# A change to a kernel

A Trainium2 kernel in raw Bass for eight cores. Each change is traced through the code before it is run; then its result is given, and at the end why.

## The inputs

From the reference program:

~~~python
kernel_name = 'mk_hybrid_d2_jaxref_1024_d737d4'
~~~

The reference program's inputs, by name, type and shape, before any split over the cores:

~~~text
L0_attn_a_x: float32 [8, 2048, 1024]
L0_attn_a_W_qkv: float32 [3072, 1024]
L0_attn_a_W_out: float32 [1024, 1024]
L0_attn_a_b_out: float32 [1024]
L0_attn_b_W_q: float32 [1024, 1024]
L0_attn_b_W_k: float32 [1024, 1024]
L0_attn_b_W_v: float32 [1024, 1024]
L0_attn_b_W_o: float32 [1024, 1024]
L0_attn_b_k_lod1: float32 [64, 2048]
L0_attn_b_v_lod1: float32 [64, 2048]
L0_attn_b_k_lod2: float32 [64, 2048]
L0_attn_b_v_lod2: float32 [64, 2048]
L0_ffn_w12: float32 [8, 2048, 1024]
L0_ffn_w3: float32 [8, 1024, 1024]
L0_ffn_shared_w1: float32 [4096, 1024]
L0_ffn_shared_w2: float32 [4096, 1024]
L0_ffn_shared_w3: float32 [1024, 4096]
L0_ffn_router_w: float32 [8, 1024]
L0_ffn_expert_bias: float32 [8]
L1_attn_a_W_DQ: float32 [1024, 32]
L1_attn_a_b_DQ: float32 [32]
L1_attn_a_W_UQ: float32 [32, 1024]
L1_attn_a_b_UQ: float32 [1024]
L1_attn_a_W_DKV: float32 [1024, 32]
L1_attn_a_b_DKV: float32 [32]
L1_attn_a_W_UK: float32 [32, 1024]
L1_attn_a_b_UK: float32 [1024]
L1_attn_a_W_UV: float32 [32, 1024]
L1_attn_a_b_UV: float32 [1024]
L1_attn_a_W_QR: float32 [32, 256]
L1_attn_a_b_QR: float32 [256]
L1_attn_a_W_KR: float32 [1024, 32]
L1_attn_a_b_KR: float32 [32]
L1_attn_a_W_O: float32 [1024, 1024]
L1_attn_a_b_O: float32 [1024]
L1_attn_b_Wq_w: float32 [1024, 1024]
L1_attn_b_Wq_b: float32 [1024]
L1_attn_b_Wk_w: float32 [1024, 1024]
L1_attn_b_Wk_b: float32 [1024]
L1_attn_b_Wv_w: float32 [1024, 1024]
L1_attn_b_Wv_b: float32 [1024]
L1_attn_b_Wo_w: float32 [1024, 1024]
L1_attn_b_Wo_b: float32 [1024]
L1_ffn_ln_gamma: float32 [1024]
L1_ffn_ln_beta: float32 [1024]
L1_ffn_mu: float32 [1024, 16, 16]
L1_ffn_scale: float32 [1]
L1_ffn_w1: float32 [16, 1024, 256]
L1_ffn_b1: float32 [16, 256]
L1_ffn_w2: float32 [16, 256, 1024]
L1_ffn_b2: float32 [16, 1024]
~~~

## The kernel

This version passes the check below. Parts that the changes do not touch are left out, as marked.

~~~python
import numpy as np
import ml_dtypes
from contextlib import ExitStack, contextmanager
import concourse.bass as bass
import concourse.mybir as mybir
from concourse.bass_utils import run_bass_kernel_spmd
F32 = mybir.dt.float32
BF16 = mybir.dt.bfloat16
AF = mybir.ActivationFunctionType
ALU = mybir.AluOpType
AX = mybir.AxisListType
BF = ml_dtypes.bfloat16
D = 1024
N = 2048
NT = N // 128
# ... lines 16 to 19 left out
MT = 39
ENGINES = ("tensor", "vector", "scalar", "gpsimd", "sync")
ALL_STEPS = ("l0a", "moe", "l0b", "moe", "l1a", "smoe", "l1b", "smoe")
def _f(a):
    return np.ascontiguousarray(np.asarray(a), dtype=np.float32)
# ... lines 25 to 27 left out
def prep_weights(I):
    W = {}
# ... lines 30 to 39 left out
    for u in range(4):
        for half in range(2):
            part = w12[:, 1024 * half + 256 * u:1024 * half + 256 * (u + 1), :]
            wu[u, :, :, :, 256 * half:256 * (half + 1)] = part.reshape(
                8, 256, 8, 128).transpose(0, 3, 2, 1)
    for v in range(2):
        part = w3[:, 512 * v:512 * (v + 1), :]
# ... lines 47 to 49 left out
    W["moe_sw12_p"] = _f(s12.reshape(2, 32, 128, 8, 128).transpose(1, 4, 3, 0, 2).reshape(
        32, 128, 8, 256))
    W["moe_sw3_p"] = _f(np.asarray(I["L0_ffn_shared_w3"]).T.reshape(
        8, 4, 128, 1024).transpose(0, 2, 1, 3))
    W["moe_router_p"] = _part(np.asarray(I["L0_ffn_router_w"]).T)
# ... lines 55 to 61 stand in the diff
    W["m_pcol"] = _f(np.stack([ar, 4096 * (1 - keep)], 1))
    W["moe_ebias_row"] = _f(np.asarray(I["L0_ffn_expert_bias"]).reshape(1, 8))
    for k in "qk":
        w = np.asarray(I["L0_attn_b_W_" + k]).T
        W[f"l0b_w{k}_p"] = _f(w.reshape(8, 128, 8, 128).transpose(2, 1, 0, 3))
    W["l0b_wv_p"] = _f(np.asarray(I["L0_attn_b_W_v"]).T.reshape(8, 128, 4, 256).transpose(
# ... lines 68 to 73 left out
    rr = np.arange(128)
# ... lines 75 to 146 left out
class P:
# ... lines 148 to 156 left out
    def sem(self, name):
        if name not in self.sems:
            self.sems[name] = self.es.enter_context(self.nc.semaphore(name))
            self.cnt[name] = 0
        return self.sems[name]
    def put(self, eng, fn, inc, wait):
        w = []
        for it in wait:
            if it is None:
                continue
            self.sem(it[0])
            if self.passed[eng].get(it[0], 0) >= it[1]:
                continue
            self.passed[eng][it[0]] = it[1]
            w = [x for x in w if x[0] != it[0]] + [it]
        tok = None
        if inc:
            self.sem(inc)
            self.cnt[inc] += 16 if inc.startswith("D") else 1
            tok = (inc, self.cnt[inc])
        self.q[eng].append((fn, inc, w))
        return tok
    def mm(self, fn, wait=(), inc=True):
        return self.put("tensor", fn, "pe" if inc else None, wait)
    def ve(self, fn, wait=()):
        return self.put("vector", fn, "dve", wait)
    def sc(self, fn, wait=()):
        return self.put("scalar", fn, "act", wait)
    def po(self, fn, wait=()):
        return self.put("gpsimd", fn, "gp", wait)
    def _emit(self, eng, fn, inc, wait):
# ... lines 188 to 193 left out
        return self.put(eng, fn, inc, w + list(wait or []))
    def t(self, fn, wait=None):
        return self._emit("tensor", fn, "pe", wait)
    def v(self, fn, wait=None):
        return self._emit("vector", fn, "dve", wait)
    def s(self, fn, wait=None):
        return self._emit("scalar", fn, "act", wait)
    def g(self, fn, wait=None):
        return self._emit("gpsimd", fn, "gp", wait)
    def dma(self, fn, wait=None, q="sync", sem=None):
        return self._emit(q, fn, sem or ("Dsy" if q == "sync" else "Dgp"), wait)
    def dwait(self, tok, eng=None):
# ... lines 206 to 214 left out
    def group(self, fns, wait=()):
        nn = len(fns)
        tok = None
        for i, fn in enumerate(fns):
            tok = self.mm(lambda e, fn=fn, i=i: fn(e, i == 0, i == nn - 1),
                          wait if i == 0 else (), inc=(i == nn - 1))
        return tok
# ... lines 222 to 259 left out
def _sbt(nc, name, shape, dt):
    _UNIQ[0] += 1
    return nc.sbuf_tensor(f"{name}_{_UNIQ[0]}", shape, dt)
# ... lines 263 to 265 left out
def make_ctx(nc, es, p, W, io_names):
    c = Ctx()
    c.nc, c.es, c.p, c.W = nc, es, p, W
    c.hbm = {}
    for name, arr in W.items():
        dt = BF16 if arr.dtype == BF else F32
        c.hbm[name] = nc.dram_tensor(name, list(arr.shape), dt, kind="ExternalInput").ap()
    for name, shape, kind in io_names:
        c.hbm[name] = nc.dram_tensor(name, shape, F32, kind=kind).ap()
# ... lines 275 to 281 left out
    c.ones_bf = sb("ones_bf", [128, 128], BF16)
# ... lines 283 to 285 left out
    c.tri = sb("tri", [128, 128], BF16)
# ... lines 287 to 293 left out
    tok = p.dma(lambda e: e.dma_start(
        out=c.tri[:], in_=c.hbm["mask_step"][:, STEP_OFF:STEP_OFF + 128]))
    for nm, dst in (("ident_bf", c.ident), ("ones_col_bf", c.ones_col_bf),
                    ("ones_row_bf", c.ones_row_bf)):
        tok = p.dma(lambda e, nm=nm, dst=dst: e.dma_start(out=dst[:], in_=c.hbm[nm]))
# ... lines 299 to 303 left out
        self.free = []
def ln_bufs(c, E, double=False, lend=None):
    L = Ctx()
    def new(name, n, d):
        return lend(n, d) if lend else E(_sbt(c.nc, name, [128, n], d))[:]
    L.nb = 2 if double else 4
    L.xb = [new(f"nxb{i}", 512, BF16) for i in range(L.nb)]
    L.sq = [new(f"nsq{i}", 512, BF16) for i in range(L.nb)]
    L.nx = 2 if double else 3
    L.xm = [new(f"nxm{i}", 512, F32) for i in range(L.nx)]
    L.mean = [new(f"nmean{i}", 512, F32) for i in range(2)]
    L.msq = new("nmsq", 512, F32)
    L.rs = new("nrs", 512, F32)
    L.double = double
    L.done = []
    return L
def ln_with(blocks, work, n):
    cur, due = iter(()), 0.0
    for nb in blocks:
        if nb is None:
            due += n / 8.0
            while due >= 1.0:
                next(cur, None)
                due -= 1.0
        else:
            for _ in cur:
                pass
            cur, due = work(nb), 0.0
    for _ in cur:
        pass
def ln_blocks(c, L, banks, ytok, gcol=None, bcol=None, gtok=()):
# ... lines 335 to 339 left out
        sl = slice(512 * nb, 512 * (nb + 1))
# ... lines 341 to 365 left out
        bsq.free = [var]
# ... lines 367 to 386 left out
    for _ in sums(0):
        yield None
    for nb in range(4):
        ahead = sums(nb + 1) if nb < 3 else iter(())
        ytok[nb] = []
        sl = slice(512 * nb, 512 * (nb + 1))
# ... lines 393 to 412 left out
        for _ in ahead:
            pass
        bsum.free = [ym]
        mean_f[nb % 2] = sb
        L.done = [sb, y, rs_t[nb], ym]
        yield nb
def load_wide(c, name, dst, col0, cols, sem, wait=()):
    src = c.hbm[name].rearrange("(i p) c -> p i c", p=128)
    tok = None
    for h in range(2):
        tok = c.p.put("gpsimd", lambda e, h=h: e.dma_start(
            out=dst[:, 4 * h:4 * h + 4, :], in_=src[:, 4 * h:4 * h + 4, col0:col0 + cols]),
            sem, wait)
# ... lines 426 to 428 left out
        self.banks = banks
# ... lines 430 to 442 left out
        b.free = free
# ... lines 444 to 447 left out
    def one(self, force=False):
# ... lines 449 to 471 left out
def emit_attn(c, cfg):
    p, nc = c.p, c.nc
    causal = cfg["causal"]
    scale = cfg["scale"]
    with scope(c) as ses:
        E = ses.enter_context
# ... lines 478 to 485 left out
        nb_t = E(_sbt(nc, "anbt", [128, 8], F32))
        nbias = [E(_sbt(nc, f"anb{i}", [128, 1], F32)) for i in range(2)]
        qa = [E(_sbt(nc, f"aqa{i}", [128, N], BF16)) for i in range(4)]
        ps = E(_pst(nc, "aps", [128, 8 * 512], F32))
        bank = [Bank(ps[:, 512 * i:512 * (i + 1)]) for i in range(8)]
# ... lines 491 to 498 left out
        def load_qk(pr, wait=()):
            w_t[pr] = [load_wide(c, cfg["w" + k], wqk[pr % 2][j], cfg[k + "off"] + 128 * pr,
                                 128, f"Dw{k}{pr % 2}", wait) for j, k in enumerate("qk")]
# ... lines 502 to 504 left out
        for j, nm in enumerate(("bq_col", "bk_col", "bout_col")):
# ... lines 506 to 510 left out
        ytok = {}
# ... lines 512 to 515 left out
        def nxt(banks):
            rot[0] += 1
            return banks[rot[0] % len(banks)]
# ... lines 519 to 533 left out
        def qk_block(pr, j, nb, b, wait=()):
# ... lines 535 to 544 left out
            if cfg.get("bq_col"):
                ev = p.ve(lambda e: e.tensor_scalar(
                    dst[:, sl], b.ap, bcols[:, 8 * j + pr:8 * j + pr + 1], s,
                    ALU.add, ALU.mult), [tok] + b_t + list(wait))
            else:
                ev = p.ve(lambda e: e.tensor_scalar_mul(dst[:, sl], b.ap, s),
                          [tok] + list(wait))
# ... lines 552 to 558 left out
        def square(pr, j, nb):
            src = (qa[pr] if j == 0 else kt_[pr % 2])[:, 512 * nb:512 * (nb + 1)]
            return p.ve(lambda e: e.tensor_mul(nb_sq[:], src, src),
                        [qk_t[(pr, j, nb)], nb_free[0]])
# ... lines 563 to 614 left out
        with scope(c) as les:
            L = ln_bufs(c, les.enter_context)
# ... lines 617 to 652 left out
        o_sb = E(_sbt(nc, "aosb", [128, 512], F32))
        s_sb = E(_sbt(nc, "assb", [128, 512], F32))
# ... lines 655 to 658 left out
        ob, sb_ = bank[4], bank[5]
        fl = Fill([bank[6], bank[7]])
        for _ in bound(0, n_last[0]):
# ... lines 662 to 699 left out
        fin = [None, None]
# ... lines 701 to 749 left out
        def weigh(t):
            pr, qb, kt, first, last = steps[t]
            if causal and kt >= 4 * qb:
                q0, pb, ex = lo(qb, kt), pt[t % 4], exps[t]
# ... lines 754 to 778 left out
def moe_hbm(c):
    nc = c.nc
# ... lines 781 to 787 stand in the diff
def moe_cast(c, n, wait=()):
    for _ in range(n):
# ... lines 790 to 793 left out
        rows = slice(128 * e8, 128 * e8 + 128)
        c.mw_t = c.p.put("gpsimd", lambda e, u=u, rows=rows: e.dma_start(
            out=c.mw[u][rows, :], in_=c.hbm["moe_u"][u, rows, :]), "Dmc", wait)
def emit_moe(c):
    p, nc = c.p, c.nc
    moe_cast(c, 48)
    off = bass.IndirectOffsetOnAxis
    with scope(c) as ses:
        E = ses.enter_context
        ring = [E(_sbt(nc, f"mrg{i}", [128, DC, 512], BF16)) for i in range(6)]
        sw12 = [E(_sbt(nc, f"msw{i}", [128, DC, 256], BF16)) for i in range(2)]
        sw3 = [E(_sbt(nc, f"msx{i}", [128, 4, 1024], BF16)) for i in range(2)]
# ... lines 806 to 819 stand in the diff
        def nxt(banks):
# ... lines 821 to 826 stand in the diff
                    out=sw12[k % 2][:], in_=c.hbm["moe_sw12_p"][k]), f"Dms{k % 2}", wait)
        def load_s3(u, wait=()):
# ... lines 829 to 832 left out
                    "Dmr", ())
        for k in range(2):
# ... lines 835 to 841 stand in the diff
        xe_free = [None]
        xe_t = {}
        x_add = {}
        ytok = {}
        sbk = [bank[0:3]]
        kk = [0]
        def shared12(u, cc, nb):
            k = 4 * u + cc
            w12 = sw12[k % 2]
            sl = slice(512 * nb, 512 * (nb + 1))
            b1, b2 = nxt(sbk[0]), nxt(sbk[0])
# ... lines 853 to 859 stand in the diff
            kk[0] += 1
            sv = p.sc(lambda e: e.activation(sil[r][:], b1.ap, AF.Silu), [m1, sil_free[r]])
            b1.free = [sv]
            xv = p.ve(lambda e: e.tensor_tensor(xe[cc][:, sl], b2.ap, sil[r][:], ALU.mult),
                      [m2, sv, xe_free[0]])
# ... lines 865 to 869 left out
        def shared():
            for u in range(8):
# ... lines 872 to 878 left out
                for nb in range(4):
                    sl = slice(512 * nb, 512 * (nb + 1))
                    for dc in range(DC):
                        b = nxt(sbk[0])
                        mm = p.group([lambda e, s0, s1, i=i, b=b, sl=sl, dc=dc, w3=w3: e.matmul(
# ... lines 884 to 889 stand in the diff
                        x_add[dc, nb] = ad
                        b.free = [ad]
# ... lines 892 to 894 left out
                load_s3(u + 2, [mm])
        sh = shared()
# ... lines 897 to 902 stand in the diff
            spare = [0]
            def lend(n, d):
# ... lines 905 to 909 left out
            L = ln_bufs(c, F, lend=lend)
            yst = [F(_sbt(nc, f"myst{i}", [128, 1024], BF16)) for i in range(2)]
            eb, iot, thr16, pcol = (f32("meb", [8]), f32("mio", [MT]), f32("mth", [NT]),
                                    f32("mpc", [2]))
# ... lines 914 to 934 stand in the diff
            def work(nb):
                yt = ytok[nb]
                for nt in range(4 * nb, 4 * nb + 4):
                    r_mm[0] = p.group([lambda e, s0, s1, i=i, nt=nt: e.matmul(
                        rb.ap[:, 8 * nt:8 * nt + 8], c.yT[i][:, 128 * nt:128 * (nt + 1)],
# ... lines 940 to 961 left out
            y_hbm = list(yst_t)
            c_t = []
            sbk[0] = bank[0:1] + bank[4:8]
            def choose():
                V = lambda fn, w=(): p.ve(fn, w)
                s1 = p.sc(lambda e: e.activation(
# ... lines 968 to 1031 left out
                b0 = V(lambda e: e.tensor_tensor(same[:, 1:MT], acc[:, 1:MT], acc[:, 0:MT - 1],
                                                 ALU.is_equal), [a, b0])
                b0 = V(lambda e: e.tensor_scalar(same[:], same[:], pcol[:, 1:2], None, ALU.mult),
                       [b0, cst])
                b0 = V(lambda e: e.scalar_tensor_tensor(same[:], acc[:], 128.0, same[:],
# ... lines 1037 to 1042 stand in the diff
                    cum[:], cum[:], st[:].unsqueeze(1).broadcast_to([128, NT, 8]), ALU.add), [a])
                a = V(lambda e: e.tensor_tensor(
                    cum[:].rearrange("p n x -> p (n x)"), cum[:].rearrange("p n x -> p (n x)"),
                    b1.ap[:, 0:128], ALU.add), [a])
                b1.free = [a]
                ca = a
# ... lines 1049 to 1116 stand in the diff
                b = nxt(bank)
                tv = b.ap.bitcast(BF16)
# ... lines 1119 to 1124 left out
                ev = p.ve(lambda e, tv=tv: e.tensor_copy(
# ... lines 1126 to 1134 left out
            for i in range(MT):
                for u in range(4):
# ... lines 1137 to 1141 left out
                    unit_free[k] = mm
                    load_unit(k + 6)
                    xt_free[i] = mm
                    r = u % 2
                    sv = p.sc(lambda e, r=r, b=b: e.activation(
# ... lines 1147 to 1153 stand in the diff
                    yield 8
                    if u == 1 and i + 1 < MT:
                        tok_turn(i + 1)
                        yield 2
                mm, ht_t[i] = turn(hg, hgT, hv, ht_free.get(i - 1))
# ... lines 1159 to 1177 left out
            r_done.extend(out_t + [unit_free[6 * MT - 1 - x] for x in range(6)])
        r_done = []
        gb = [[ring[a][:].rearrange("p i x -> p (i x)").bitcast(F32)[
# ... lines 1181 to 1201 stand in the diff
                both(nt + 1)
                for h in range(2):
                    b = nxt(bank)
# ... lines 1205 to 1223 left out
        share = (3072.0 - 640.0 - 480.0) / (MT * 54.0)
        for x in routed():
            n_rt += x
            while n_sh[0] - 640.0 < share * n_rt:
# ... lines 1228 to 1234 stand in the diff
        p.barall()
def emit_l0b(c):
    p, nc = c.p, c.nc
    SC = 1.0 / 8.0
    with scope(c) as ses:
        E = ses.enter_context
        qa = [E(_sbt(nc, f"bqa{i}", [128, N], BF16)) for i in range(8)]
# ... lines 1242 to 1258 left out
        nb_t = E(_sbt(nc, "bnbt", [128, 8], F32))
        nbias = [E(_sbt(nc, f"bnb{i}", [128, 2], F32)) for i in range(2)]
        ps = E(_pst(nc, "bps", [128, 8 * 512], F32))
        bank = [Bank(ps[:, 512 * i:512 * (i + 1)]) for i in range(8)]
        fb = [bank[2], bank[3]]
# ... lines 1264 to 1270 left out
        def load_qk(pr, wait=()):
# ... lines 1272 to 1274 left out
        def load_v(g, wait=()):
# ... lines 1276 to 1293 left out
        c_t = p.dma(lambda e: e.dma_start(out=eb2[:], in_=c.hbm["l0b_e128"]))
        ytok = {}
        rot = [0]
        def nxt(banks):
            rot[0] += 1
            return banks[rot[0] % len(banks)]
# ... lines 1300 to 1353 left out
        pair = [0]
        hs_free = [None]
        t1_free = [None]
        sq_free = [None]
# ... lines 1358 to 1460 left out
        first = project(0)
        with scope(c) as les:
            L = ln_bufs(c, les.enter_context)
# ... lines 1464 to 1481 left out
        o_sb = E(_sbt(nc, "bosb", [128, 512], F32))
        s_sb = E(_sbt(nc, "bssb", [128, 512], F32))
# ... lines 1484 to 1624 left out
        ob, sb_ = bank[4], bank[5]
        streams = []
        def add_stream(gen, first=False):
# ... lines 1628 to 1640 left out
        def one(force=False):
# ... lines 1642 to 1676 left out
        fin = [None]
# ... lines 1678 to 1707 left out
        def weigh(t):
# ... lines 1709 to 1716 left out
            elif kind == "edge":
                m, r, k = m_t[(pr, qb, j)]
                ex = p.ve(lambda e: e.scalar_tensor_tensor(
# ... lines 1720 to 1794 left out
def emit_l1a(c):
    p, nc = c.p, c.nc
    SC = float(1.0 / np.sqrt(160.0))
    with scope(c) as ses:
        E = ses.enter_context
        wc = E(_sbt(nc, "lwc", [128, DC, 96], BF16))
        bc = E(_sbt(nc, "lbc", [96, 1], F32))
        wuq = E(_sbt(nc, "lwuq", [33, 1024], BF16))
        wuk = E(_sbt(nc, "lwuk", [128, 8, 65], BF16))
        wqr = E(_sbt(nc, "lwqr", [33, 8, 65], BF16))
# ... lines 1805 to 1810 left out
        ka = E(_sbt(nc, "lka", [128, N], BF16))
        cq = E(_sbt(nc, "lcq", [33, N], BF16))
        vl = E(_sbt(nc, "lvl", [128, NT, 32], BF16))
        qc = [E(_sbt(nc, f"lqc{i}", [128, 512], BF16)) for i in range(2)]
        qa = [E(_sbt(nc, f"lqa{i}", [128, 4, 512], BF16)) for i in range(2)]
        pt = [E(_sbt(nc, f"lpt{i}", [128, 2, 512], BF16)) for i in range(4)]
        sqk = E(_sbt(nc, "lsqk", [65, 512], BF16))
        mxk = E(_sbt(nc, "lmxk", [128, 8], F32))
        mxq = E(_sbt(nc, "lmxq", [128, 8], F32))
        nbt = E(_sbt(nc, "lnbt", [128, 4], F32))
        nbias = [E(_sbt(nc, f"lnb{i}", [128, 1], F32)) for i in range(2)]
        o_sb = E(_sbt(nc, "losb", [128, 512], F32))
        s_sb = E(_sbt(nc, "lssb", [128, 512], F32))
        ol = [[E(_sbt(nc, f"lol{i}{j}", [128, 512], BF16)) for j in range(2)]
              for i in range(2)]
        ps = E(_pst(nc, "lps", [128, 8 * 512], F32))
        bank = [Bank(ps[:, 512 * i:512 * (i + 1)]) for i in range(8)]
        def cast_in(dst, name, sem):
            return p.put("gpsimd", lambda e: e.dma_start(out=dst, in_=c.hbm[name]), sem, ())
        wc_t = cast_in(wc[:], "l1a_wc", "Dl0")
        for d, n in ((wuq, "l1a_wuq_aug"), (wuk, "l1a_wuk_aug"), (wqr, "l1a_wqr_aug"),
                     (wuv, "l1a_wuvT"), (buv, "l1a_buv_col")):
            wq_t = cast_in(d[:], n, "Dl1")
# ... lines 1834 to 1836 left out
        z_t = p.po(lambda e: e.memset(ka[64:128, :], 0.0))
        for i in range(2):
            z_t = p.po(lambda e, i=i: e.memset(qa[i][64:128, :, :], 0.0))
        p.ve(lambda e: e.memset(ka[64:65, :], 1.0), [z_t])
        one_t = p.ve(lambda e: e.memset(cq[32:33, :], 1.0))
        rot = [0]
# ... lines 1843 to 1852 stand in the diff
            sq_free[0] = mm
            m = p.ve(lambda e: e.tensor_reduce(out, b.ap, AX.X, ALU.max), [mm])
            b.free = [m]
            return m
        k_t = {}
# ... lines 1858 to 1863 stand in the diff
            def latents(nb):
                sl = slice(512 * nb, 512 * (nb + 1))
                b = bank[nb % 2]
# ... lines 1867 to 1880 stand in the diff
                    tv = tb.ap.bitcast(BF16)[:, 0:32]
                    tr = p.mm(lambda e, tv=tv, kt=kt: e.transpose(
                        tv, ka[0:32, 128 * kt:128 * (kt + 1)], c.ident[0:32, 0:32]),
                        tb.free + [k_t[nb]])
# ... lines 1885 to 1941 stand in the diff
                    b = nxt(fb)
                    w = b.free + [wo_t, wq_t]
                    for j in range(4):
                        h = 4 * g + j
                        mm = p.mm(lambda e, h=h, j=j, h2=h2, b=b: e.matmul(
# ... lines 1947 to 1951 left out
                    ev = p.ve(lambda e, g=g, h2=h2, b=b: e.tensor_copy(
# ... lines 1953 to 1972 left out
        ol_free = {}
        def outproj(qb):
            sl = slice(512 * qb, 512 * (qb + 1))
            for oc in range(DC):
# ... lines 1977 to 1983 left out
                b.free = [p.ve(lambda e, oc=oc, b=b: e.scalar_tensor_tensor(
                    c.xT[oc][:, sl], b.ap, bout[:, oc:oc + 1], c.xT[oc][:, sl],
                    ALU.add, ALU.add), [mm])]
                ol_free[qb] = mm
                yield
        sps = [ps[:, 1024 * i:1024 * (i + 1)].rearrange("p (h x) -> p h x", h=2)
# ... lines 1990 to 1996 stand in the diff
            while n > 0 and fill:
                try:
                    next(fill[0])
# ... lines 2000 to 2005 left out
        fin = [None]
# ... lines 2007 to 2022 left out
        def av_step(t):
            u, kt = steps[t]
            first, last = kt == 0, kt == NT - 1
            for dst, b in ((0, ob), (1, sb_)):
                w = [exps[(t, 0)], exps[(t, 1)]] + v_t[-1:] + (b.free if first else [])
                for j in range(4):
                    pb = pt[(2 * t + j // 2) % 4]
                    lhs = vl[:, kt, :] if dst == 0 else c.ones_bf[:, 0:32]
                    mm = p.mm(lambda e, j=j, pb=pb, lhs=lhs, b=b: e.matmul(
                        b.ap[32 * j:32 * j + 32, :], lhs, pb[:, j % 2, :],
                        start=first, stop=last, tile_position=(0, 32 * j)),
                        w, inc=(dst == 1 and j == 3))
                    w = ()
            avs[t] = mm
# ... lines 2037 to 2047 stand in the diff
            u, kt = steps[t]
            if kt == 0 and u + 1 < 8:
                fill.append(prep(u + 1))
            if t == 0:
                fill.append(out_weights())
# ... lines 2053 to 2061 left out
def emit_smoe(c):
    p, nc = c.p, c.nc
    RING = 4
    with scope(c) as ses:
        E = ses.enter_context
# ... lines 2067 to 2077 left out
        mt = E(_sbt(nc, "smt", [128, NT], F32))
        zt = E(_sbt(nc, "szt", [128, NT], F32))
# ... lines 2080 to 2084 left out
        bank = [Bank(ps[:, 512 * i:512 * (i + 1)]) for i in range(8)]
# ... lines 2086 to 2101 left out
        def load_four(q, wait=()):
# ... lines 2103 to 2111 left out
        for nm, dst in (("sm_gamma_col", gcol[:]), ("sm_beta_col", bcol[:]),
                        ("sm_b1_p", b1[:])):
# ... lines 2114 to 2116 left out
        one_t = p.ve(lambda e: e.memset(one1[:], 1.0))
        rot = [0]
        def nxt(banks):
            rot[0] += 1
            return banks[rot[0] % len(banks)]
        work = bank[4:6]
        tsp = bank[6:8]
        with scope(c) as les:
            L = ln_bufs(c, les.enter_context, double=True)
# ... lines 2126 to 2370 left out
        for nb in range(4):
# ... lines 2372 to 2417 left out
        for nb in range(4):
# ... lines 2419 to 2436 left out
    _ = (inputs["L0_attn_b_v_lod1"], inputs["L0_attn_b_k_lod2"],
         inputs["L0_attn_b_v_lod2"])
    W = prep_weights(inputs)
# ... lines 2440 to 2450 left out
~~~

## The check

Each version is built for the chip and then run in the instruction-level simulator with its race detector on. The run must end, and the outputs must be finite and agree with the reference within bounds. A version can fail by a data race, a semaphore race, a deadlock, NaN or inf, wrong values, a read of memory that it has not written, or a refusal by the build. The simulator fills memory that was never written with NaN and refuses most reads of bytes that still belong to an earlier tile.

## Change 1, to the kernel above

~~~diff
--- before.py
+++ after.py
@@ -55,7 +55,7 @@
     ar = np.arange(128)
     W["m_ltri"] = (ar[:, None] < ar[None, :]).astype(BF)
     W["m_idf"] = np.eye(128, dtype=np.float32)
-    W["m_tokid"] = _f(ar[:, None] + 128 * np.arange(16)[None, :])
+    W["m_iop"] = _f(np.tile(ar, (128, 1)))
     W["m_iota"] = _f(np.tile(np.arange(MT), (128, 1)))
     W["m_thr"] = _f(np.tile(128 * np.arange(16), (128, 1)))
     keep = ar % 8 == ar // 16
@@ -781,7 +781,6 @@
     dt = lambda n, s, d: nc.dram_tensor(n, s, d, kind="Internal").ap()
     c.mw = [dt(f"mwbf{u}", [1024, 4096], BF16) for u in range(6)]
     c.ytok = dt("mytok", [N, 1024], BF16)
-    c.slots = dt("mslots", [MT * 128, 2], F32)
     c.mout = dt("mout", [MT * 128, 1024], F32)
     c.mw_n = 0
     c.mw_t = None
@@ -806,14 +805,12 @@
         rsl = E(_sbt(nc, "mrs", [128, DC, 8], BF16))
         tri = E(_sbt(nc, "mtri", [128, 128], BF16))
         idf = E(_sbt(nc, "midf", [128, 128], F32))
-        tokid = E(_sbt(nc, "mtid", [128, NT], F32))
-        slt = E(_sbt(nc, "mslt", [128, MT, 2], F32))
+        slt = E(_sbt(nc, "mslt", [128, MT], F32))
         xe = [E(_sbt(nc, f"mxe{i}", [128, N], BF16)) for i in range(4)]
         sil = [E(_sbt(nc, f"msil{i}", [128, 512], F32)) for i in range(2)]
         tokx = E(_sbt(nc, "mtokx", [128, MT], mybir.dt.uint32))
         widx = E(_sbt(nc, "mwidx", [128, MT], mybir.dt.uint32))
         posu = [E(_sbt(nc, f"mposu{i}", [128, NT], mybir.dt.uint32)) for i in range(2)]
-        pair = E(_sbt(nc, "mpair", [128, 2, NT, 2], F32))
         ps = E(_pst(nc, "mps", [128, 8 * 512], F32))
         bank = [Bank(ps[:, 512 * i:512 * (i + 1)]) for i in range(8)]
         rot = [0]
@@ -821,6 +818,7 @@
             rot[0] += 1
             return banks[rot[0] % len(banks)]
         s12_t, s3_t = {}, {}
+        last_mm = [None]
         def load_s12(k, wait=()):
             if k < 32:
                 s12_t[k] = p.put("gpsimd", lambda e: e.dma_start(
@@ -835,7 +833,7 @@
             load_s12(k)
         load_s3(0)
         load_s3(1)
-        for nm, dst in (("m_ltri", tri), ("m_idf", idf), ("m_tokid", tokid)):
+        for nm, dst in (("m_ltri", tri), ("m_idf", idf)):
             cst = p.put("sync", lambda e, nm=nm, dst=dst: e.dma_start(
                 out=dst[:], in_=c.hbm[nm]), "Dmq", ())
         sil_free = [None, None]
@@ -853,7 +851,7 @@
             m1 = p.group([lambda e, s0, s1, i=i: e.matmul(
                 b1.ap, w12[:, i, 0:128], c.yT[i][:, sl], start=s0, stop=s1)
                 for i in range(DC)], b1.free + [s12_t[k], ytok[nb][-1]])
-            m2 = p.group([lambda e, s0, s1, i=i: e.matmul(
+            last_mm[0] = m2 = p.group([lambda e, s0, s1, i=i: e.matmul(
                 b2.ap, w12[:, i, 128:256], c.yT[i][:, sl], start=s0, stop=s1)
                 for i in range(DC)], b2.free)
             r = kk[0] % 2
@@ -884,6 +882,7 @@
                             b.ap, w3[:, i, 128 * dc:128 * (dc + 1)], xe[i][:, sl],
                             start=s0, stop=s1) for i in range(4)],
                             b.free + [s3_t[u], xe_t[nb]])
+                        last_mm[0] = mm
                         ad = p.ve(lambda e, b=b, sl=sl, dc=dc: e.tensor_tensor(
                             c.xT[dc][:, sl], c.xT[dc][:, sl], b.ap, ALU.add),
                             [mm, x_add.get((dc, nb))])
@@ -897,6 +896,24 @@
         n_sh = [0.0]
         def go():
             n_sh[0] += next(sh, 0)
+        last_row = []
+        unit_t = {}
+        unit_free = {}
+        def load_unit(k, wait=()):
+            if k >= 6 * MT:
+                return
+            i, u = k // 6, k % 6
+            def fetch(e):
+                if not last_row:
+                    last_row.append(e.to_reg(1023))
+                return e.indirect_dma_start(
+                    ring[u][:].rearrange("p i x -> p (i x)"), None, c.mw[u],
+                    off(ap=widx[:, i:i + 1], axis=0), bounds_check=last_row[0],
+                    oob_is_err=False)
+            unit_t[k] = p.put("gpsimd", fetch, f"Dmu{u}",
+                              [unit_free.get(k - 6), c.mw_t] + list(wait))
+        tx_t = []
+        wi_ = []
         with scope(c) as les:
             F = les.enter_context
             f32 = lambda n, s: F(_sbt(nc, n, [128] + s, F32))
@@ -914,21 +931,21 @@
             same = f32("msame", [MT])
             sc, sl_, m8, gt, eq, pre, mk, pm, i0, i1, cum, tot = (
                 f32(f"mt{i}", [NT, 8]) for i in range(12))
-            room, q0 = f32("mrm", [NT]), f32("mq0", [NT])
+            room = f32("mrm", [NT])
+            pos, wgt, lo, tl, rk = ([f32(f"m{n}{k}", [NT]) for k in range(2)]
+                                    for n in ("pos", "wgt", "lo", "tl", "rk"))
+            part = [[F(_sbt(nc, f"mpt{k}{x}", [128, NT], BF16)) for x in range(3)]
+                    for k in range(2)]
+            iop, sum_ = f32("miop", [128]), f32("msum", [MT])
             cmp = f32("mcmp", [8, NT])
             ne, nt8, st = f32("mne", [8]), f32("mnt", [8]), f32("mst", [8])
             acc = f32("macc", [MT])
-            zero = f32("mzero", [2 * MT])
             mkb = F(_sbt(nc, "mmkb", [128, NT, 8], BF16))
             p.put("sync", lambda e: e.dma_start(
                 out=eb[:], in_=c.hbm["moe_ebias_row"].broadcast_to([128, 8])), "Dmq", ())
-            for nm, dst in (("m_iota", iot), ("m_thr", thr16), ("m_pcol", pcol)):
+            for nm, dst in (("m_iota", iot), ("m_thr", thr16), ("m_pcol", pcol), ("m_iop", iop)):
                 cst = p.put("sync", lambda e, nm=nm, dst=dst: e.dma_start(
                     out=dst[:], in_=c.hbm[nm]), "Dmq", ())
-            zt = p.po(lambda e: e.memset(zero[:], 0.0))
-            z_t = p.put("sync", lambda e: e.dma_start(
-                out=c.slots.rearrange("(p i) two -> p (i two)", p=128), in_=zero[:]),
-                "Dmz", [zt])
             yst_t = [None, None]
             rb = bank[3]
             r_mm = [None]
@@ -1037,6 +1054,7 @@
                                                         ALU.mult, ALU.add), [b0])
                 wi_t = V(lambda e: e.tensor_scalar(widx[:], same[:], pcol[:, 0:1], None, ALU.add),
                          [b0])
+                wi_.append(wi_t)
                 yield
                 a = V(lambda e: e.tensor_scalar_mul(st[:], st[:], 128.0), [wi_t])
                 a = V(lambda e: e.tensor_tensor(
@@ -1049,68 +1067,101 @@
                 for k, ik in ((0, i0), (1, i1)):
                     a = V(lambda e, ik=ik: e.tensor_tensor(pm[:], ik[:], cum[:], ALU.mult),
                           [ca, it, a])
-                    a = V(lambda e: e.tensor_reduce(q0[:], pm[:], AX.X, ALU.add), [a])
-                    pu = V(lambda e, k=k: e.tensor_copy(posu[k][:], q0[:]), [a])
-                    a = V(lambda e, ik=ik: e.tensor_tensor(pm[:], ik[:], sc[:], ALU.mult), [pu])
-                    a = V(lambda e, k=k: e.tensor_reduce(pair[:, k, :, 1], pm[:], AX.X, ALU.add),
-                          [a])
-                    a = V(lambda e, k=k: e.tensor_copy(pair[:, k, :, 0], tokid[:]), [a])
+                    a = V(lambda e, k=k: e.tensor_reduce(pos[k][:], pm[:], AX.X, ALU.add), [a])
+                    pt_.append(a)
+                    V(lambda e, k=k: e.tensor_copy(posu[k][:], pos[k][:]), [a])
+                    a = V(lambda e, ik=ik: e.tensor_tensor(pm[:], ik[:], sc[:], ALU.mult), [a])
+                    a = V(lambda e, k=k: e.tensor_reduce(wgt[k][:], pm[:], AX.X, ALU.add), [a])
+                    wt_.append(a)
                 yield
-                c_t.extend([a, s1, wi_t])
+                for k in range(2):
+                    one, rhs, val = hot[k], col[k], cols[k]
+                    a = V(lambda e, k=k: e.tensor_scalar(
+                        lo[k][:], pos[k][:], 1.0 / 128.0, -127.0 / 256.0, ALU.mult, ALU.add),
+                        [pt_[k]])
+                    a = V(lambda e, k=k: e.tensor_scalar_add(lo[k][:], lo[k][:], 12582912.0), [a])
+                    ti = V(lambda e, k=k: e.tensor_scalar_add(tl[k][:], lo[k][:], -12582912.0), [a])
+                    rr = V(lambda e, k=k: e.scalar_tensor_tensor(
+                        rk[k][:], tl[k][:], -128.0, pos[k][:], ALU.mult, ALU.add), [ti])
+                    o1 = V(lambda e, k=k, val=val: e.tensor_tensor(
+                        val, iot[:].unsqueeze(1).broadcast_to([128, NT, MT]),
+                        tl[k][:].unsqueeze(2).broadcast_to([128, NT, MT]), ALU.is_equal), [ti, cst])
+                    V(lambda e, k=k, one=one: e.tensor_tensor(
+                        one, iop[:].unsqueeze(1).broadcast_to([128, NT, 128]),
+                        rk[k][:].unsqueeze(2).broadcast_to([128, NT, 128]), ALU.is_equal), [rr])
+                    yield
+                    s0 = p.sc(lambda e, val=val, rhs=rhs: e.activation(
+                        rhs[:, :, 0, :], val, AF.Identity, scale=pcol[:, 0:1]), [o1])
+                    h0 = V(lambda e, k=k: e.tensor_copy(part[k][0][:], wgt[k][:]), [wt_[k]])
+                    h1 = V(lambda e, k=k: e.tensor_tensor(
+                        lo[k][:], wgt[k][:], part[k][0][:], ALU.subtract), [h0, ti])
+                    h2 = V(lambda e, k=k: e.tensor_copy(part[k][1][:], lo[k][:]), [h1])
+                    h3 = V(lambda e, k=k: e.tensor_tensor(
+                        lo[k][:], lo[k][:], part[k][1][:], ALU.subtract), [h2])
+                    h4 = V(lambda e, k=k: e.tensor_copy(part[k][2][:], lo[k][:]), [h3])
+                    for x, src in enumerate([thr16] + part[k]):
+                        a = V(lambda e, x=x, src=src, val=val, rhs=rhs: e.tensor_tensor(
+                            rhs[:, :, 1 + x, :], val,
+                            src[:].unsqueeze(2).broadcast_to([128, NT, MT]), ALU.mult),
+                            [o1, h4, cst])
+                        if x % 2:
+                            yield
+                    for nt in range(NT):
+                        mm = p.mm(lambda e, k=k, nt=nt, one=one, rhs=rhs: e.matmul(
+                            rb.ap[:, 0:5 * MT], one[:, nt, :],
+                            rhs[:, nt, :, :].rearrange("p x i -> p (x i)"),
+                            start=(k == 0 and nt == 0), stop=(k == 1 and nt == NT - 1)),
+                            rb.free + [a, s0] if nt == 0 else (), inc=(nt == NT - 1))
+                    yield
+                c_t.extend([mm, s1, wi_t])
+                a = V(lambda e: e.tensor_copy(sum_[:], rb.ap[:, 0:MT]), [mm])
+                a = V(lambda e: e.tensor_tensor(sum_[:], sum_[:], rb.ap[:, MT:2 * MT], ALU.add), [a])
+                tx_t.append(V(lambda e: e.tensor_copy(tokx[:], sum_[:]), [a]))
+                a = V(lambda e: e.tensor_copy(slt[:], rb.ap[:, 2 * MT:3 * MT]))
+                for x in (3, 4):
+                    a = V(lambda e, x=x: e.tensor_tensor(
+                        slt[:], slt[:], rb.ap[:, x * MT:(x + 1) * MT], ALU.add), [a])
+                rb.free = [a]
+                c_t.append(a)
+            pt_, wt_ = [], []
+            flat = [ring[r][:].rearrange("p i x -> p (i x)") for r in (3, 4, 5)]
+            hot = [flat[2][:, 2048 * k:2048 * (k + 1)].rearrange("p (n x) -> p n x", n=NT)
+                   for k in range(2)]
+            col = [flat[k][:, 0:5 * NT * MT].rearrange("p (n x i) -> p n x i", n=NT, x=5)
+                   for k in range(2)]
+            cols = [flat[k][:, 3200:3200 + NT * MT].rearrange("p (n i) -> p n i", n=NT)
+                    for k in range(2)]
+            loaded = False
             for _ in choose():
+                if wi_ and not loaded:
+                    loaded = True
+                    for k in range(3):
+                        load_unit(k, wi_ + L.done)
                 go()
-            a, s1, wi_t = c_t
+            sl_mm, s1, wi_t, sl_t = c_t
             sbk[0] = bank
-            for k in range(2):
-                for nt in range(NT):
-                    sc_t = p.put("gpsimd", lambda e, k=k, nt=nt: e.indirect_dma_start(
-                        c.slots, off(ap=posu[k][:, nt:nt + 1], axis=0), pair[:, k, nt, :], None),
-                        "Dmw", [a, z_t])
-            sl_t = p.put("sync", lambda e: e.dma_start(
-                out=slt[:], in_=c.slots.rearrange("(i p) two -> p i two", p=128)), "Dmv", [sc_t])
-            done0 = L.done + [a, s1] + y_hbm
+            done0 = L.done + [sl_t, tx_t[0], s1] + y_hbm
         xg = E(_sbt(nc, "mxg", [128, 1024], BF16))
         xgT = [E(_sbt(nc, f"mxt{i}", [128, DC, 128], BF16)) for i in range(2)]
         hg = E(_sbt(nc, "mhg", [128, 1024], BF16))
         hgT = E(_sbt(nc, "mht", [128, DC, 128], BF16))
         silr = [E(_sbt(nc, f"msir{i}", [128, 256], F32)) for i in range(2)]
         o = E(_sbt(nc, "mo", [128, 1024], F32))
-        last_row = []
-        unit_t = {}
-        unit_free = {}
         xg_t = {}
         xg_free = {}
-        uk = [0]
-        def load_unit(k):
-            if k >= 6 * MT:
-                return
-            i, u = k // 6, k % 6
-            def fetch(e):
-                if not last_row:
-                    last_row.append(e.to_reg(1023))
-                return e.indirect_dma_start(
-                    ring[u][:].rearrange("p i x -> p (i x)"), None, c.mw[u],
-                    off(ap=widx[:, i:i + 1], axis=0), bounds_check=last_row[0],
-                    oob_is_err=False)
-            unit_t[k] = p.put("gpsimd", fetch, f"Dmu{u}",
-                               [unit_free.get(k - 6), wi_t, c.mw_t] + (done0 if i == 0 else []))
         def load_tok(i):
             if i >= MT:
                 return
             xg_t[i] = p.put("gpsimd", lambda e: e.indirect_dma_start(
                 xg[:], None, c.ytok, off(ap=tokx[:, i:i + 1], axis=0)),
                 "Dmg", [xg_free.get(i - 1), tx_t[0]] + done0)
-        tx_t = []
         def routed():
             xt_t, xt_free, hg_t, hg_free, ht_t, ht_free, o_t = {}, {}, {}, {}, {}, {}, {}
             si_free = [None, None]
             out_t = [None]
-            for k in range(6):
-                load_unit(k)
-            while n_sh[0] < 450:
-                go()
-            tx_t.append(p.ve(lambda e: e.tensor_copy(tokx[:], slt[:, :, 0]), [sl_t]))
             load_tok(0)
+            for k in range(3, 6):
+                load_unit(k, [sl_mm, wi_t])
             while n_sh[0] < 640:
                 go()
             def turn(src, dst, wait, wfree):
@@ -1147,7 +1198,7 @@
                         silr[r][:], b.ap[:, 0:256], AF.Silu), [mm, si_free[r]] + done0)
                     hv = p.ve(lambda e, r=r, b=b, i=i, u=u: e.scalar_tensor_tensor(
                         hg[:, 256 * u:256 * (u + 1)], b.ap[:, 256:512],
-                        slt[:, i, 1:2], silr[r][:], ALU.mult, ALU.mult),
+                        slt[:, i:i + 1], silr[r][:], ALU.mult, ALU.mult),
                         [sv, hg_free.get(i - 1)] + done0)
                     b.free = [hv]
                     si_free[r] = hv
@@ -1181,21 +1232,21 @@
             :, 1024 * k:1024 * (k + 1)] for k in range(2)] for a in range(6)]
         def collect():
             g_free, g_t = {}, {}
-            def fetch(nt):
+            def fetch(nt, wait=()):
                 if nt < NT:
                     for k in range(2):
                         g_t[nt] = p.put("gpsimd", lambda e, k=k: e.indirect_dma_start(
                             gb[nt % 6][k], None, c.mout,
                             off(ap=posu[k][:, nt:nt + 1], axis=0)), f"Dmk{nt % 6}",
-                            r_done + [g_free.get(nt - 6)])
+                            r_done + [g_free.get(nt - 6)] + list(wait))
             sm = {}
             def both(nt):
                 if nt < NT:
                     g0, g1 = gb[nt % 6]
                     sm[nt] = p.ve(lambda e: e.tensor_tensor(g0, g0, g1, ALU.add), [g_t[nt]])
             for nt in range(6):
-                fetch(nt)
-            yield 0
+                fetch(nt, [last_mm[0]])
+                yield 0
             both(0)
             for nt in range(NT):
                 a = nt % 6
@@ -1228,7 +1279,7 @@
                 go()
         n0 = n_sh[0]
         for k, x in enumerate(collect()):
-            while n_sh[0] - n0 < 64.0 + 26.0 * k and n_sh[0] < 3072:
+            while n_sh[0] - n0 < 14.0 + (14.0 * k if k < 6 else 26.0 * k - 72.0) and n_sh[0] < 3072:
                 go()
         for _ in sh:
             pass
@@ -1843,10 +1894,15 @@
         def nxt(banks):
             rot[0] += 1
             return banks[rot[0] % len(banks)]
-        fb = [bank[6], bank[7]]
+        fb = [bank[2], bank[3]]
         sq_free = [None]
-        def norm_max(src, rows, out, banks, wait):
-            sq = p.ve(lambda e: e.tensor_mul(sqk[0:rows, :], src, src), wait + [sq_free[0]])
+        def square(src, rows, wait, engine):
+            if engine == "scalar":
+                return p.sc(lambda e: e.activation(sqk[0:rows, :], src, AF.Square),
+                            wait + [sq_free[0]])
+            return p.ve(lambda e: e.tensor_mul(sqk[0:rows, :], src, src),
+                        wait + [sq_free[0]])
+        def norm_max(rows, out, banks, sq):
             b = nxt(banks)
             mm = p.mm(lambda e: e.matmul(b.ap, c.ones_bf[0:rows, :], sqk[0:rows, :],
                                          start=True, stop=True), b.free + [sq])
@@ -1858,6 +1914,56 @@
         q_t = {}
         km_t = []
         v_t = []
+        qa_t = {}
+        nb_t = {}
+        qc_free = [None, None]
+        s_done = {}
+        e_done = {}
+        def prep(u):
+            qb, g = u // 2, u % 2
+            sl = slice(512 * qb, 512 * (qb + 1))
+            qd = qa[u % 2]
+            qv, sq, mt = {}, {}, None
+            for op, j in (("q", 0), ("q", 1), ("r", 0), ("q", 2), ("n", 0), ("r", 1), ("q", 3),
+                          ("n", 1), ("r", 2), ("n", 2), ("r", 3), ("n", 3)):
+                h = 4 * g + j
+                r = j % 2
+                if op == "n":
+                    mt = norm_max(65, mxq[:, 4 * (u % 2) + j:4 * (u % 2) + j + 1], fb, sq[j])
+                    yield
+                    continue
+                b = nxt(fb)
+                if op == "q":
+                    mm = p.mm(lambda e, h=h, b=b: e.matmul(
+                        b.ap, wuq[0:33, 128 * h:128 * (h + 1)], cq[0:33, sl],
+                        start=True, stop=True), b.free + [q_t[qb], one_t, wq_t])
+                    qv[j] = p.ve(lambda e, b=b, r=r: e.tensor_copy(qc[r][:], b.ap),
+                                 [mm, qc_free[r]])
+                    b.free = [qv[j]]
+                else:
+                    p.mm(lambda e, h=h, b=b: e.matmul(
+                        b.ap[0:65, :], wqr[0:33, h, :], cq[0:33, sl], start=True, stop=False),
+                        b.free, inc=False)
+                    mm = p.mm(lambda e, h=h, b=b, r=r: e.matmul(
+                        b.ap[0:65, :], wuk[:, h, :], qc[r][:], start=False, stop=True), [qv[j]])
+                    qc_free[r] = mm
+                    ev = p.ve(lambda e, b=b, j=j: e.tensor_scalar_mul(
+                        qd[0:65, j, :], b.ap[0:65, :], SC), [mm, s_done.get(u - 2)])
+                    b.free = [ev]
+                    sq[j] = square(qd[0:65, j, :], 65, [ev], "vector")
+                yield
+            qa_t[u] = ev
+            m1 = p.ve(lambda e: e.tensor_reduce(nbt[:, 0:1], mxq[:, 4 * (u % 2):4 * (u % 2) + 4],
+                                                AX.X, ALU.max), [mt])
+            m2 = p.ve(lambda e: e.tensor_mul(nbt[:, 1:2], nbt[:, 0:1], mxk[:, 4:5]),
+                      [m1, km_t[-1]])
+            l1 = p.sc(lambda e: e.activation(nbt[:, 2:3], nbt[:, 1:2], AF.Ln), [m2])
+            l2 = p.sc(lambda e: e.activation(nbt[:, 3:4], nbt[:, 2:3], AF.Exp, scale=0.5), [l1])
+            nb_t[u] = p.ve(lambda e: e.tensor_scalar(
+                nbias[u % 2][:], nbt[:, 3:4], -1.0, -2.0, ALU.mult, ALU.add),
+                [l2, e_done.get(u - 2)])
+            yield
+        first = prep(0)
         with scope(c) as les:
             L = ln_bufs(c, les.enter_context)
             ytok = {}
@@ -1867,14 +1973,15 @@
                 tok = p.group([lambda e, st, sp, i=i: e.matmul(
                     b.ap[0:96, :], wc[:, i, :], c.yT[i][:, sl], start=st, stop=sp)
                     for i in range(DC)], b.free + [ytok[nb][-1], wc_t])
-                k_t[nb] = p.ve(lambda e: e.tensor_scalar(
-                    ka[0:64, sl], b.ap[0:64, :], bc[0:64, 0:1], None, ALU.add),
+                k_t[nb] = p.sc(lambda e: e.activation(
+                    ka[0:64, sl], b.ap[0:64, :], AF.Identity, bias=bc[0:64, 0:1]),
                     [tok, bc_t, one_t])
-                q_t[nb] = p.ve(lambda e: e.tensor_scalar(
-                    cq[0:32, sl], b.ap[64:96, :], bc[64:96, 0:1], None, ALU.add), [tok])
+                q_t[nb] = p.sc(lambda e: e.activation(
+                    cq[0:32, sl], b.ap[64:96, :], AF.Identity, bias=bc[64:96, 0:1]), [tok])
                 b.free = [q_t[nb]]
-                km_t.append(norm_max(ka[0:65, sl], 65, mxk[:, nb:nb + 1],
-                                     [bank[2], bank[3]], [k_t[nb]]))
+                sq = square(ka[0:65, sl], 65, [k_t[nb]], "scalar")
+                yield
+                km_t.append(norm_max(65, mxk[:, nb:nb + 1], [bank[2], bank[3]], sq))
                 for j in range(4):
                     kt = 4 * nb + j
                     tb = bank[2 + j % 2]
@@ -1885,57 +1992,17 @@
                     v_t.append(p.ve(lambda e, tv=tv, kt=kt: e.tensor_copy(vl[:, kt, :], tv),
                                     [tr]))
                     tb.free = [v_t[-1]]
+                    yield
             def work(nb):
-                latents(nb)
-                yield
-            ln_with(ln_blocks(c, L, [(bank[4], bank[5]), (bank[6], bank[7])], ytok), work, 1)
-        km = p.ve(lambda e: e.tensor_reduce(mxk[:, 4:5], mxk[:, 0:4], AX.X, ALU.max),
-                  km_t[-1:])
-        qa_t = {}
-        nb_t = {}
-        qc_free = [None, None]
-        s_done = {}
-        e_done = {}
-        def prep(u):
-            qb, g = u // 2, u % 2
-            sl = slice(512 * qb, 512 * (qb + 1))
-            qd = qa[u % 2]
-            mt = None
-            for j in range(4):
-                h = 4 * g + j
-                b = nxt(fb)
-                r = j % 2
-                mm = p.mm(lambda e, h=h, b=b: e.matmul(
-                    b.ap, wuq[0:33, 128 * h:128 * (h + 1)], cq[0:33, sl],
-                    start=True, stop=True), b.free + [q_t[qb], one_t, wq_t])
-                qv = p.ve(lambda e, b=b, r=r: e.tensor_copy(qc[r][:], b.ap),
-                          [mm, qc_free[r]])
-                b.free = [qv]
-                yield
-                b = nxt(fb)
-                p.mm(lambda e, h=h, b=b: e.matmul(
-                    b.ap[0:65, :], wqr[0:33, h, :], cq[0:33, sl], start=True, stop=False),
-                    b.free, inc=False)
-                mm = p.mm(lambda e, h=h, b=b, r=r: e.matmul(
-                    b.ap[0:65, :], wuk[:, h, :], qc[r][:], start=False, stop=True), [qv])
-                qc_free[r] = mm
-                ev = p.ve(lambda e, b=b, j=j: e.tensor_scalar_mul(
-                    qd[0:65, j, :], b.ap[0:65, :], SC), [mm, s_done.get(u - 2)])
-                b.free = [ev]
-                yield
-                mt = norm_max(qd[0:65, j, :], 65, mxq[:, 4 * (u % 2) + j:4 * (u % 2) + j + 1],
-                              fb, [ev])
-                yield
-            qa_t[u] = ev
-            m1 = p.ve(lambda e: e.tensor_reduce(nbt[:, 0:1], mxq[:, 4 * (u % 2):4 * (u % 2) + 4],
-                                                AX.X, ALU.max), [mt])
-            m2 = p.ve(lambda e: e.tensor_mul(nbt[:, 1:2], nbt[:, 0:1], mxk[:, 4:5]), [m1, km])
-            l1 = p.sc(lambda e: e.activation(nbt[:, 2:3], nbt[:, 1:2], AF.Ln), [m2])
-            l2 = p.sc(lambda e: e.activation(nbt[:, 3:4], nbt[:, 2:3], AF.Exp, scale=0.5), [l1])
-            nb_t[u] = p.ve(lambda e: e.tensor_scalar(
-                nbias[u % 2][:], nbt[:, 3:4], -1.0, -2.0, ALU.mult, ALU.add),
-                [l2, e_done.get(u - 2)])
-            yield
+                yield from latents(nb)
+                if nb:
+                    for _ in range(4):
+                        next(first, None)
+                        yield
+            ln_with(ln_blocks(c, L, [(bank[4], bank[5]), (bank[6], bank[7])], ytok), work, 8)
+        km_t.append(p.ve(lambda e: e.tensor_reduce(mxk[:, 4:5], mxk[:, 0:4], AX.X, ALU.max),
+                         km_t[-1:]))
+        fb[:] = bank[6:8]
         def out_weights():
             for g in range(2):
                 for h2 in range(2):
@@ -1990,7 +2057,7 @@
                for i in range(2)]
         s_free = [bank[0].free + bank[1].free, bank[2].free + bank[3].free]
         ob, sb_ = bank[4], bank[5]
-        for _ in prep(0):
+        for _ in first:
             pass
         fill = []
         def run_fill(n):
@@ -2037,11 +2104,11 @@
             if last:
                 qb, g = u // 2, u % 2
                 c1 = p.ve(lambda e: e.tensor_copy(o_sb[:], ob.ap), [mm, fin[0]])
-                c2 = p.ve(lambda e: e.tensor_copy(s_sb[:], sb_.ap), [mm])
+                c2 = p.sc(lambda e: e.activation(s_sb[:], sb_.ap, AF.Ln), [mm, fin[0]])
                 ob.free, sb_.free = [c1], [c2]
-                rc = p.ve(lambda e: e.reciprocal(s_sb[:], s_sb[:]), [c2])
+                rc = p.sc(lambda e: e.activation(s_sb[:], s_sb[:], AF.Exp, scale=-1.0), [c2])
                 fin[0] = ol_t[(qb, g)] = p.ve(lambda e: e.tensor_mul(
-                    ol[qb % 2][g][:], o_sb[:], s_sb[:]), [rc, ol_free.get(qb - 2)])
+                    ol[qb % 2][g][:], o_sb[:], s_sb[:]), [c1, rc, ol_free.get(qb - 2)])
                 if g == 1:
                     fill.append(outproj(qb))
         for t in range(len(steps)):
~~~

### Trace

1. The diff, in order.
 - `m_tokid` becomes `m_iop` [128,128]. DRAM `c.slots` goes, and with it `tokid`, `pair`, `zero`, `Dmz`, `Dmw`, `Dmv`. `slt` shrinks to [128,39].
 - `last_mm` records shared-expert matmuls. `load_unit` moves earlier and takes a wait list.
 - `choose()` builds slot tables by one-hot matmuls into `rb` = bank 3, with scratch in rings 3, 4 and 5. Units 0-2 load during `choose`, units 3-5 in `routed`.
 - `collect` adds a `last_mm` wait and now yields after each of its six first fetches; its pacing changes.
 - L1a: `norm_max` splits into `square` and a matmul part. `k_t`, `q_t` and K squares move to ScalarE. `prep(0)` starts inside the norm on banks 2, 3.
 - Softmax denominator: reciprocal becomes Ln then Exp(-x).

2. Scratch sizes. A ring slot is 8*512 = 4096 bf16. `hot` takes 2*16*128 = 4096. `col` takes 5*16*39 = 3120, and `cols` runs 3200 to 3824. Nothing overlaps. Matmul output is 5*39 = 195 fp32 columns, inside one 512-column bank.

3. Arithmetic of the slots. For pos = 128t+r, `lo` is t + r/128 - 127/256: r=0 gives t-0.496, r=127 gives t+0.496. Adding and subtracting 12582912.0 in separate instructions rounds both to t, and `rk` gives r. Factors 0..127 and 128*nt (at most 1920) are exact in bf16, and the weight is split in three bf16 parts. Out[r, x*39+i] sums over tokens on the contraction axis, the old "(i p)" layout. Empty slots get token 0 and weight 0, as the zeroed DRAM did. Values agree.

4. Accumulation group. `start` holds only at k=0, nt=0 and `stop` at k=1, nt=15. During `choose`, `sbk[0] = bank[0:1] + bank[4:8]` leaves bank 3 alone. PE waits `[a, s0]` at each k; `a` is later on VectorE than `one`, so both operands are finished. Readers of `rb` wait `mm`, and `rb.free = [a]` guards reuse.

5. VectorE chain: `lo` is rewritten by h1 after `[h0, ti]`, and h2, h3, h4 chain. `val` written by o1 is read by ScalarE behind `[o1]`. `thr16`, `iop` and `iot` are covered by the last `cst`, since `m_iop` is last in that loop and the count is the total on `Dmq`.

6. Do early unit loads hit lent norm buffers? The norm needs 4+4+6+4+2+2 = 22 KiB, three rings. Loads 0-2 wait `wi_ + L.done`. `lend`'s body is left out, so its placement is not shown; packed from ring 0 it never reaches rings 3-5. Loads 3-5 wait `sl_mm`, and that matmul waits for the ScalarE and VectorE users of the scratch. `c_t` now holds four entries and is unpacked into four.

7. The closing `les` scope: `done0` holds `sl_t`, the last VectorE write; it follows `mm`, hence `s0`, hence the read of `pcol`. `posu` precedes it too. Growth in `les` is under 1.5 KiB; the printed tiles there come to about 13 KiB against 16 KiB of `xg` to `o` later. Persistent tiles shrink.

8. `collect`: can GpSimd wait on `last_mm` while that matmul waits on a load behind it? The loads it needs (`s12_t[k]`, `s3_t[u]`) are put on the gpsimd queue before the matmul is emitted, so they precede the fetch. No cycle. `fetch` keeps `r_done`.

9. L1a, ScalarE moves: bias and input both begin at partition 64 for `q_t`. `k_t` waits `[tok, bc_t, one_t]`, so row 64 of `ka` is ready for the Square. Banks 2 and 3 are shared by transposes, `norm_max` and `prep`, each behind `b.free` or `tb.free`. `fb[:] = bank[6:8]` comes after the norm, which leaves its own free tokens.

10. `sqk` is single. Is each square consumed before the next? Inside `prep` the order is q0 q1 r0 q2 n0 r1 q3 n1 r2 n2 r3 n3, so each r meets its n. But `work` takes four steps per block: nb=1 does q0 q1 r0 q2 and stops with head 0's square unread. At nb=2 `latents` calls `square(ka...)`, waiting `sq_free[0]`, which is the matmul of nb=1. It overwrites `sqk`. Then n0 reads K's squares instead of head 0's. This is a real logical fault.

11. Is it a data race? Writers are VectorE (head 0) and ScalarE (K block 2). The ScalarE Square waits `k_t[2]`, behind PE, behind `ytok[2][-1]`. `ln_with` advances n/8 step per `None`, so n=8 suggests about eight steps per block. Step 8 of `work(1)` (square, four transposes, q0, q1, r0) emits the VectorE square near the end of block 2, perhaps after `ytok[2][-1]`. However, `for _ in ahead` may then run the tail of `sums(3)`, where `var` is made; if the following `rs` runs on ScalarE behind `var`, ScalarE is ordered after head 0's square. The deciding lines (341-412) are left out. n0 on PE follows the latents' `norm_max`, which waited the ScalarE write, so the read is ordered.

12. Effect on values. `mxq` feeds only `nbias`, one shift with the same value on every partition, shared by numerator and denominator, so it cancels. A K norm in place of scaled head 0's norm normally makes the shift larger or leaves another head in charge. With moderate norms, exp(-shift) stays in fp32 and bf16 range. Only a shift near 90 or more would bring a zero sum and an infinite Ln; the weight scales are not shown.

13. Does step 10 recur? At nb=2 the steps are n0 r1 q3 n1, and at nb=3 r2 n2 r3 n3; both end with nothing pending. The rest of `first` runs the bias part with `km_t[-1]`, by then the reduced maximum.

14. Denominator: `c2` waits `[mm, fin[0]]`, `rc` waits `c2`, and the product waits `[c1, rc, ...]`. The Trainium skill's ScalarE page gives exp errors near 165 ULP, harmless here. Both operands are legal from PSUM and SBUF.

15. Weighing. The MoE rewrite closes everywhere in the printed lines. The riskiest access is the overwrite of `sqk` by `square(ka[0:65, sl], ...)` at nb=2. Its data effect cancels in the softmax, and its ordering probably closes through the tail of `for _ in ahead`. A race from this write ranks first among failures, then underflow to NaN. The forecast is a narrow pass.

Verdict before the run: it passes the check (chance of passing: 60 in 100).

### Result

The version failed with a data race.

~~~text
RaceCondition: Single-core race (core 0)
WRITE(lsqk_298) without proper synchronization with prior op WRITE(lsqk_298) which is DVE instruction #3664, but this WRITE is only synchronized with DVE instructions through #3662.
Prior Instruction I-30979 : DVE TensorTensor wait:S[dve]>=3663 out=[dt.bfloat16@lsqk_298_set:[[512, 65], [1, 512]]] in=[dt.bfloat16@lqa0_292_set:[[2048, 65], [1, 512]], dt.bfloat16@lqa0_292_set:[[2048, 65], [1, 512]]] op=AluOpType.mult  update:S[dve]++1
Current Instruction I-31067 : ACT Activation wait:S[act]>=2109 out=[dt.bfloat16@lsqk_298_set:[[512, 65], [1, 512]]] in=[dt.bfloat16@lka_287_set+1024:[[2048, 65], [1, 512]], 0, 1, 0] func=ActivationFunctionType.Square  update:S[act]++1
~~~

## Trying a fix

Step 10 found this fault: #3664 (I-30979), reading `lqa0`, is head 0's pending square; I-31067, reading `lka` at +1024, is K block 2's Square, ordered only through #3662. Each four-step slice must consume its squares; moving `n0` forward does that, correcting the maximum too.

~~~diff
--- before.py
+++ after.py
@@ -1925,5 +1925,5 @@
             qd = qa[u % 2]
             qv, sq, mt = {}, {}, None
-            for op, j in (("q", 0), ("q", 1), ("r", 0), ("q", 2), ("n", 0), ("r", 1), ("q", 3),
+            for op, j in (("q", 0), ("q", 1), ("r", 0), ("n", 0), ("q", 2), ("r", 1), ("q", 3),
                           ("n", 1), ("r", 2), ("n", 2), ("r", 3), ("n", 3)):
                 h = 4 * g + j
~~~

The slices become q0 q1 r0 n0, q2 r1 q3 n1 and r2 n2 r3 n3, so none leaves a square pending. The K Square then waits for n0's matmul, which itself waited for the VectorE write. Both `qc` buffers stay guarded by `qc_free`, and the step and bank counts are unchanged. The remaining risk is a second fault later in L1a, hidden by this race; most printed waits there close. Chance of passing: 87 in 100.

The patched version passed the check.

The run confirms that the new order closes the race; the patched version was not run on a chip. The patch cures the fault: each head's square is read before the next K block overwrites `sqk`. It gives up q2's place between r0's square and n0. "Each four-step slice must consume its squares" holds only while K and `prep` share `sqk`. A change to `range(4)` could bring the fault back.

## Why change 1 failed

The deciding rule comes from the code: `sq_free[0]` names the last reader of `sqk`, not a later write by another engine. While a square is still unread, that token is stale, and waiting for it protects neither the write nor its coming read.

Before the change, `norm_max` emitted square and matmul together, and both kinds of square ran on VectorE.

The Trainium skill's overview states that engines run in parallel and meet only through semaphores, so a chip has the hazard too. How far outputs would move is not run; the value feeds only the softmax shift.

The trace in hindsight. Step 11 went wrong. It found both writers, then let an unseen norm instruction supply the order: "if the following `rs` runs on ScalarE behind `var`, ScalarE is ordered". Step 15 turned that guess into "its ordering probably closes".

The printed code spoke against relying on it. The wait on the reader was stale, as step 10 had found. `work(1)` also has nine yields: five from `latents`, four from `first`. The r0 step is the eighth. With n=8, `ln_with` takes one step of `work(1)` per `None`, so r0 is emitted at the eighth `None` of block 2, when `ytok[2]` is already complete, behind every norm instruction that `k_t[2]` covers. The trace left this at "perhaps after `ytok[2][-1]`".

Step 10 was right about the overwrite and should have carried the verdict. The older kernel also ran `prep(0)` after the norm, so no K square could come between a head's square and its read. The patched version does not have step 10's overwrite.

To carry over. When a scratch write and its read are split into separate steps and other work also writes the same scratch, list every write that can fall between each write and its read. A new write must be ordered after the last write and after every read of it. If that write has only one reader, and the reader itself waited for the write, a wait on that reader gives both, as n0's matmul does in the patch. A wait on an older reader gives neither.
